# A change to a kernel

A Trainium2 kernel in Tile. Each change is traced through the code before it is run; then its result is given, and at the end why.

## The inputs

From the reference program:

~~~python
kernel_name = 'mk_vit_tower_d1_tok_img256_e98e00'
~~~

The reference program's inputs, by name, type and shape:

~~~text
x: float32 [4, 64, 512, 64]
L0_tok_W: float32 [256, 1152]
L0_attn_Wq: float32 [256, 256]
L0_attn_bq: float32 [256]
L0_attn_Wk: float32 [256, 256]
L0_attn_bk: float32 [256]
L0_attn_Wv: float32 [256, 256]
L0_attn_bv: float32 [256]
L0_attn_decay: float32 [256]
L0_attn_ln1_g: float32 [256]
L0_attn_ln1_b: float32 [256]
L0_attn_W1: float32 [1024, 256]
L0_attn_b1: float32 [1024]
L0_attn_W2: float32 [256, 1024]
L0_attn_b2: float32 [256]
L0_attn_ln2_g: float32 [256]
L0_attn_ln2_b: float32 [256]
L0_ffn_router_w: float32 [8, 256]
L0_ffn_w1: float32 [8, 256, 256]
L0_ffn_b1: float32 [8, 256]
L0_ffn_w2: float32 [8, 256, 256]
L0_ffn_b2: float32 [8, 256]
~~~

## The kernel

This version passes the check below.

~~~python
from contextlib import ExitStack
from itertools import zip_longest
import numpy as np
import concourse.bass as bass
import concourse.tile as tile
from concourse import mybir
from concourse.bass import ts
from concourse.masks import make_identity
from concourse._compat import with_exitstack
F32 = mybir.dt.float32
I32 = mybir.dt.int32
AF = mybir.ActivationFunctionType
ALU = mybir.AluOpType
AX = mybir.AxisListType
P = 128
PATCH, STRIDE = 16, 8
NF = PATCH // 2 + 1
EPS = 1e-5
TERMS = list(range(NF)) + [NF + f for f in range(1, NF - 1)]
BQ, BK, BV, DEC, G1, B1, G2, B2, MB1, EB1 = 0, 2, 4, 6, 8, 10, 12, 14, 16, 24
@with_exitstack
def vit_tower_kernel(
    ctx: ExitStack,
    tc: tile.TileContext,
    x: bass.AP,
    coef: bass.AP,
    wtok: bass.AP,
    wqkv: bass.AP,
    vecs: bass.AP,
    w1: bass.AP,
    w2: bass.AP,
    mb2: bass.AP,
    rw: bass.AP,
    wex: bass.AP,
    route_c: bass.AP,
    out: bass.AP,
):
    nc = tc.nc
    B, NBLK, _, XW = x.shape
    D = wtok.shape[1]
    C = P // 2
    H = w1.shape[1]
    E = rw.shape[1]
    KD, KH = D // P, H // P
    J = STRIDE // 2
    TT = 4
    BLK = TT * P
    U = TT // 2
    NV = 8
    NE = XW // (J * NV) // 2 + 1
    NO = NE - 1
    NT = len(TERMS)
    S = 2 * P
    NW = wex.shape[1]
    NB = B * NBLK
    NTOK = NB * BLK
    RW = D + 4
    FIRST, DIFF, SECOND, NUMBER = D, D + 1, D + 2, D + 3
    PERB = 2 * BLK // S
    FULL = [max(0, PERB * n - (E - 1)) for n in range(NB)]
    FULL.append(PERB * NB + E - 1)
    REG = NTOK + S
    SPARE = E - 1
    ROWS = E * REG + SPARE * S
    KMAX = FULL[NB] - FULL[NB - 1]
    const = ctx.enter_context(tc.tile_pool(name="const", bufs=1))
    xpool = ctx.enter_context(tc.tile_pool(name="xp", bufs=2))
    def load_x(i):
        xb = xpool.tile([P, XW], F32, name="xb")
        nc.sync.dma_start(out=xb, in_=x[i // NBLK, i % NBLK])
        return xb
    weff = const.tile([P, 2 * J, D], F32)
    wsum = const.tile([P, J, D], F32)
    with tc.tile_pool(name="prep", bufs=1) as prep:
        cf = prep.tile([P, 8, NT], F32)
        nc.sync.dma_start(out=cf, in_=coef)
        wf = prep.tile([P, NT, D], F32)
        wv = wtok.rearrange("(r c) d -> c r d", c=C)
        for h in range(2):
            rows = slice(h * C, (h + 1) * C)
            nc.sync.dma_start(out=wf[rows, 0:NF, :], in_=wv[:, 0:NF, :])
            nc.sync.dma_start(out=wf[rows, NF:NT, :], in_=wv[:, NF + 1 : 2 * NF - 1, :])
        xs = {0: load_x(0)}
        eo = prep.tile([P, 2, J, D], F32)
        freq = list(range(NF)) + list(range(1, NF - 1))
        for odd in range(2):
            terms = [r for r in range(NT) if freq[r] % 2 == odd]
            for j in range(J):
                eng = nc.vector
                for r in terms:
                    if r == terms[0]:
                        eng.tensor_scalar(eo[:, odd, j, :], wf[:, r, :], cf[:, j, r : r + 1], None, ALU.mult)
                    else:
                        eng.scalar_tensor_tensor(
                            eo[:, odd, j, :], wf[:, r, :], cf[:, j, r : r + 1], eo[:, odd, j, :], ALU.mult, ALU.add
                        )
            if odd == 0:
                nc.scalar.mul(wsum, eo[:, 0], 2.0)
        nc.vector.tensor_tensor(weff[:, 0:J, :], eo[:, 0], eo[:, 1], ALU.add)
        nc.vector.tensor_tensor(weff[:, J:, :], eo[:, 0], eo[:, 1], ALU.subtract)
    vec = const.tile([P, vecs.shape[1]], F32)
    nc.sync.dma_start(out=vec, in_=vecs)
    wqkv_sb = const.tile([P, 3, KD, D], F32)
    nc.sync.dma_start(out=wqkv_sb, in_=wqkv.rearrange("w (k p) d -> p w k d", p=P))
    w1_sb = const.tile([P, KD, H], F32)
    nc.sync.dma_start(out=w1_sb, in_=w1.rearrange("(k p) h -> p k h", p=P))
    w2_sb = const.tile([P, KH, D], F32)
    nc.sync.dma_start(out=w2_sb, in_=w2.rearrange("(k p) d -> p k d", p=P))
    rw_sb = const.tile([P, KD, E], F32)
    nc.sync.dma_start(out=rw_sb, in_=rw.rearrange("(k p) e -> p k e", p=P))
    mb2_sb = const.tile([P, D], F32)
    nc.sync.dma_start(out=mb2_sb, in_=mb2.partition_broadcast(P))
    rc = const.tile([P, 2, P], F32)
    nc.sync.dma_start(out=rc, in_=route_c)
    ident = const.tile([P, P], F32)
    make_identity(nc, ident)
    mhalf = const.tile([P, 2, TT], F32)
    nc.gpsimd.memset(mhalf, -0.5)
    key0 = const.tile([P, TT, E], F32)
    for e in range(E):
        nc.gpsimd.memset(key0[:, :, e : e + 1], float(E - e))
    tile_f = const.tile([1, KMAX], F32)
    nc.gpsimd.iota(tile_f, pattern=[[1, KMAX]], base=0, channel_multiplier=0, allow_small_or_imprecise_dtypes=True)
    ones_e = const.tile([1, E], F32)
    nc.gpsimd.memset(ones_e, 1.0)
    euler = const.tile([P, TT], F32)
    nc.gpsimd.memset(euler, float(np.e))
    first = const.tile([P, E + 1], F32)
    for e in range(E + 1):
        nc.gpsimd.memset(first[:, e : e + 1], float(e * REG))
    cnt = const.tile([P, E], F32)
    nc.gpsimd.tensor_copy(cnt, first[:, :E])
    taken = const.tile([1, E], F32)
    nc.gpsimd.memset(taken, 0.0)
    none = const.tile([P, 2, RW], F32)
    nc.gpsimd.memset(none, 0.0)
    nc.gpsimd.iota(
        none[:, :, NUMBER : NUMBER + 1].bitcast(I32), pattern=[[1, 2]], base=NTOK, channel_multiplier=2
    )
    dram = ctx.enter_context(tc.tile_pool(name="dram", bufs=1, space=bass.MemoryType.DRAM))
    one = ctx.enter_context(tc.tile_pool(name="one", bufs=1))
    two = ctx.enter_context(tc.tile_pool(name="two", bufs=2))
    three = ctx.enter_context(tc.tile_pool(name="three", bufs=3))
    four = ctx.enter_context(tc.tile_pool(name="four", bufs=4))
    six = ctx.enter_context(tc.tile_pool(name="six", bufs=6))
    five = ctx.enter_context(tc.tile_pool(name="five", bufs=5))
    small = ctx.enter_context(tc.tile_pool(name="small", bufs=2))
    p_mm = ctx.enter_context(tc.tile_pool(name="p_mm", bufs=4, space=bass.MemoryType.PSUM))
    p_tm = ctx.enter_context(tc.tile_pool(name="p_tm", bufs=3, space=bass.MemoryType.PSUM))
    p_sm = ctx.enter_context(tc.tile_pool(name="p_sm", bufs=1, space=bass.MemoryType.PSUM))
    class Norm:
        def __init__(self):
            self.st = small.tile([P, TT, 6], F32, name="st")
            self.mv = small.tile([P, TT, 2], F32, name="mv")
        def stats(self, src, t):
            nc.vector.bn_stats(self.st[:, t, :], src[:, t, :])
            nc.vector.bn_aggr(self.mv[:, t, :], self.st[:, t, :])
        def factors(self, twice=False):
            n = 2 if twice else 1
            self.rstd = small.tile([P, n, TT], F32, name=f"rstd{n}")
            nc.gpsimd.tensor_scalar(self.rstd[:, 0, :], self.mv[:, :, 1], EPS, None, ALU.add)
            if twice:
                nc.gpsimd.tensor_scalar(
                    self.rstd[:, 1, :], self.mv[:, :, 1], 1.0 + EPS, EPS * EPS, ALU.mult, ALU.add
                )
            nc.gpsimd.tensor_tensor(self.rstd, self.rstd, mhalf[:, 0:n, :], ALU.pow)
        def apply(self, dst, src, i=0):
            for t in range(TT):
                nc.vector.tensor_scalar(
                    dst[:, t, :D],
                    src[:, t, :],
                    self.mv[:, t, 0:1],
                    self.rstd[:, i, t : t + 1],
                    ALU.subtract,
                    ALU.mult,
                )
    def to_features(dst, src, g=None, b=None, scan=False):
        for k in range(KD):
            ps = p_mm.tile([P, BLK], F32, name="mm")
            for t in range(TT):
                nc.tensor.transpose(ps[:, ts(t, P)], src[:, t, ts(k, P)], ident)
            if g is None:
                nc.scalar.copy(dst[:, k, :], ps)
            else:
                into = dst[:, k, :]
                if scan:
                    into = into.rearrange("p (u q r) -> p u r q", u=U, r=2)
                    ps = ps.rearrange("p (u r q) -> p u r q", u=U, r=2)
                nc.scalar.activation(
                    into, ps, AF.Identity, bias=vec[:, b + k : b + k + 1], scale=vec[:, g + k : g + k + 1]
                )
    def feature_mm(w, rhs, m):
        ps = p_mm.tile([P, BLK], F32, name="mm")
        for k in range(KD):
            nc.tensor.matmul(ps, lhsT=w[:, k, ts(m, P)], rhs=rhs[:, k, :], start=k == 0, stop=k == KD - 1)
        return ps
    carry = const.tile([P, KD], F32)
    class Block:
        def __init__(self, i):
            self.i = i
        def differences(self, xb):
            self.xb = xb
            ev = xb[:, : J * NV * NE].rearrange("p (j v n) -> p j v n", j=J, v=NV)
            od = xb[:, J * NV * NE :].rearrange("p (j v n) -> p j v n", j=J, v=NV)
            self.xd = one.tile([P, 2, J, NV, NO], F32, name="xd")
            nc.vector.tensor_tensor(self.xd[:, 0], ev[:, :, :, :NO], od, ALU.subtract)
            nc.vector.tensor_tensor(self.xd[:, 1], ev[:, :, :, 1:], od, ALU.subtract)
        def embed(self):
            od = self.xb[:, J * NV * NE :].rearrange("p (j w) -> p j w", j=J)
            xd = self.xd.rearrange("p i j v n -> p i j (v n)")
            self.h = three.tile([P, TT, D], F32, name="h")
            ps = p_tm.tile([P, U, D], F32, name="tm")
            for u in range(U):
                for j in range(J):
                    nc.tensor.matmul(
                        ps[:, u, :], lhsT=od[:, j, ts(u, P)], rhs=wsum[:, j, :], start=j == 0, stop=j == J - 1
                    )
            ms = one.tile([P, U, D], F32, name="ms")
            nc.scalar.copy(ms, ps)
            norm = Norm()
            for u in range(U):
                yield
                ps = p_tm.tile([P, 2, D], F32, name="tm")
                for i in range(2):
                    for j in range(J):
                        nc.tensor.matmul(
                            ps[:, i, :],
                            lhsT=xd[:, i, j, ts(u, P)],
                            rhs=weff[:, i * J + j, :],
                            start=j == 0,
                            stop=j == J - 1,
                        )
                nc.vector.tensor_tensor(
                    self.h[:, ts(u, 2), :], ps, ms[:, u : u + 1, :].to_broadcast([P, 2, D]), ALU.add
                )
                for i in range(2):
                    norm.stats(self.h, 2 * u + i)
            norm.factors(twice=True)
            self.z = one.tile([P, TT, D], F32, name="z")
            self.zz = one.tile([P, TT, D], F32, name="zz")
            norm.apply(self.zz, self.h, 1)
            norm.apply(self.z, self.h, 0)
        def features1(self):
            self.hT = two.tile([P, KD, BLK], F32, name="hT")
            to_features(self.hT, self.zz, G1, B1, scan=True)
        def retention(self, m):
            if m == 0:
                self.kv = one.tile([P, KD, BLK], F32, name="kv")
                self.ret = one.tile([P, KD, BLK], F32, name="ret")
            ks = two.tile([P, BLK], F32, name="ks")
            at = slice(m, m + 1)
            pk = feature_mm(wqkv_sb[:, 1], self.hT, m)
            nc.scalar.activation(ks, pk, AF.Identity, bias=vec[:, BK + m : BK + m + 1])
            pv = feature_mm(wqkv_sb[:, 2], self.hT, m)
            nc.vector.scalar_tensor_tensor(
                self.kv[:, m, :], pv, vec[:, BV + m : BV + m + 1], ks, ALU.add, ALU.mult
            )
            nc.vector.tensor_tensor_scan(
                ks,
                vec[:, DEC + m : DEC + m + 1].to_broadcast([P, BLK]),
                self.kv[:, m, :],
                0.0 if self.i % NBLK == 0 else carry[:, at],
                ALU.mult,
                ALU.add,
            )
            nc.vector.tensor_copy(carry[:, at], ks[:, BLK - 1 : BLK])
            pq = feature_mm(wqkv_sb[:, 0], self.hT, m)
            nc.vector.scalar_tensor_tensor(
                self.ret[:, m, :], pq, vec[:, BQ + m : BQ + m + 1], ks, ALU.add, ALU.mult
            )
        def residual(self):
            norm = Norm()
            for u in range(U):
                ps = p_tm.tile([P, 2, D], F32, name="tm")
                for i in range(2):
                    for k in range(KD):
                        nc.tensor.transpose(
                            ps[:, i, ts(k, P)], self.ret[:, k, u * 2 * P + i : (u + 1) * 2 * P : 2], ident
                        )
                nc.vector.tensor_tensor(self.z[:, ts(u, 2), :], ps, self.z[:, ts(u, 2), :], ALU.add)
                for i in range(2):
                    norm.stats(self.z, 2 * u + i)
            norm.factors()
            self.zz = one.tile([P, TT, D], F32, name="zz")
            norm.apply(self.zz, self.z)
            nc.vector.tensor_tensor(self.h, self.h, self.z, ALU.add)
            nc.vector.tensor_tensor(self.h, self.h, mb2_sb.unsqueeze(1).to_broadcast([P, TT, D]), ALU.add)
        def features2(self):
            self.hT = two.tile([P, KD, BLK], F32, name="hT")
            to_features(self.hT, self.zz, G2, B2)
        def mlp_in(self, m):
            if m == 0:
                self.aT = one.tile([P, KH, BLK], F32, name="aT")
            ps = feature_mm(w1_sb, self.hT, m)
            nc.scalar.activation(self.aT[:, m, :], ps, AF.Relu, bias=vec[:, MB1 + m : MB1 + m + 1])
        def mlp_out(self, u):
            if u == 0:
                self.norm = Norm()
            ps = p_tm.tile([P, 2, D], F32, name="tm")
            for i in range(2):
                for k in range(KH):
                    nc.tensor.matmul(
                        ps[:, i, :],
                        lhsT=self.aT[:, k, ts(u * 2 + i, P)],
                        rhs=w2_sb[:, k, :],
                        start=k == 0,
                        stop=k == KH - 1,
                    )
            nc.vector.tensor_tensor(self.h[:, ts(u, 2), :], ps, self.h[:, ts(u, 2), :], ALU.add)
            for i in range(2):
                self.norm.stats(self.h, u * 2 + i)
            if u == U - 1:
                self.norm.factors()
                self.tok = two.tile([P, TT, RW], F32, name="tok")
                self.norm.apply(self.tok, self.h)
                nc.vector.tensor_tensor(self.h, self.h, self.tok[:, :, :D], ALU.add)
                to = out[ts(self.i, BLK), :].rearrange("(u q r) d -> q u (r d)", q=P, r=2)
                self.stored = nc.sync.dma_start(out=to, in_=self.h.rearrange("p (u r) d -> p u (r d)", r=2))
                unordered("sums", self.stored, ())
                nc.gpsimd.iota(
                    self.tok[:, :, NUMBER : NUMBER + 1].bitcast(I32),
                    pattern=[[2 * P, U], [1, 2]],
                    base=self.i * BLK,
                    channel_multiplier=2,
                )
        def features3(self):
            self.tokT = one.tile([P, KD, BLK], F32, name="tokT")
            to_features(self.tokT, self.tok)
        def logits(self, t):
            if t == 0:
                self.lg = p_sm.tile([P, TT, E], F32, name="sm")
            for k in range(KD):
                nc.tensor.matmul(
                    self.lg[:, t, :],
                    lhsT=self.tokT[:, k, ts(t, P)],
                    rhs=rw_sb[:, k, :],
                    start=k == 0,
                    stop=k == KD - 1,
                )
        def choose(self):
            ps = self.lg
            shape = [P, TT, E]
            def wide(a):
                return a.unsqueeze(2).to_broadcast(shape)
            lg = small.tile(shape, F32, name="lg")
            top = small.tile([P, TT], F32, name="top")
            first_key = self.tok[:, :, FIRST]
            nc.vector.tensor_copy(lg, ps)
            nc.vector.tensor_reduce(top, lg, AX.X, ALU.max)
            nc.vector.tensor_tensor(lg, lg, wide(top), ALU.subtract)
            key = small.tile(shape, F32, name="key")
            self.oh = oh = small.tile([P, 2, TT, E], F32, name="oh")
            nc.vector.scalar_tensor_tensor(key, lg, 0.0, key0, ALU.is_equal, ALU.mult)
            nc.vector.tensor_reduce(first_key, key, AX.X, ALU.max)
            nc.vector.tensor_tensor(oh[:, 0], key, wide(first_key), ALU.is_equal)
            nc.vector.scalar_tensor_tensor(lg, oh[:, 0], -3.0e38, lg, ALU.mult, ALU.add)
            second = small.tile([P, TT], F32, name="second")
            nc.vector.tensor_reduce(second, lg, AX.X, ALU.max)
            nc.vector.tensor_tensor(key, lg, wide(second), ALU.is_equal)
            nc.vector.tensor_tensor(key, key, key0, ALU.mult)
            nc.vector.tensor_reduce(top, key, AX.X, ALU.max)
            nc.vector.tensor_tensor(oh[:, 1], key, wide(top), ALU.is_equal)
            self.both = small.tile(shape, F32, name="both")
            nc.vector.tensor_tensor(self.both, oh[:, 0], oh[:, 1], ALU.add)
            self.ex = small.tile([P, TT], F32, name="ex")
            nc.gpsimd.tensor_tensor(self.ex, euler, second, ALU.pow)
        def place(self):
            oh = self.oh
            ps = p_sm.tile([P, 2, TT, E], F32, name="sm")
            for i in range(2):
                nc.tensor.matmul(ps[:, i], lhsT=rc[:, i, :], rhs=self.both, start=True, stop=True)
            before = small.tile([P, TT, E], F32, name="before")
            nc.vector.tensor_copy(before[:, 0, :], cnt)
            for t in range(TT):
                to = cnt if t == TT - 1 else before[:, t + 1, :]
                nc.vector.tensor_tensor(to, ps[:, 1, t, :], before[:, t, :], ALU.add)
            nc.vector.tensor_tensor(before, ps[:, 0], before, ALU.add)
            nc.vector.tensor_tensor(oh, oh, before.unsqueeze(1).to_broadcast([P, 2, TT, E]), ALU.mult)
            row = small.tile([P, 2, TT], I32, name="row")
            rowf = small.tile([P, 2, TT], F32, name="rowf")
            nc.vector.tensor_reduce(rowf, oh, AX.X, ALU.add)
            nc.vector.tensor_copy(row, rowf)
            share = small.tile([P, TT], F32, name="share")
            nc.vector.tensor_scalar(share, self.ex, 1.0, None, ALU.add)
            nc.vector.reciprocal(share, share)
            nc.vector.tensor_tensor(self.tok[:, :, SECOND], share, self.ex, ALU.mult)
            nc.vector.tensor_tensor(self.tok[:, :, DIFF], share, self.tok[:, :, SECOND], ALU.subtract)
            writes = []
            for t in range(TT):
                for c in range(2):
                    write = nc.gpsimd.indirect_dma_start(
                        out=xbuf,
                        out_offset=bass.IndirectOffsetOnAxis(ap=row[:, c, t : t + 1], axis=0),
                        in_=self.tok[:, t, :],
                        in_offset=None,
                    )
                    unordered("rows", write, ())
                    writes.append(write)
            if self.i == 0:
                spare = xbuf[E * REG :, :].rearrange("(i p c) d -> p i (c d)", i=SPARE, p=P)
                to = none.rearrange("p c d -> p (c d)").unsqueeze(1).to_broadcast([P, SPARE, 2 * RW])
                write = nc.sync.dma_start(out=spare, in_=to)
                unordered("rows", write, ())
                writes.append(write)
                write = nc.sync.dma_start(
                    out=out[NTOK:, :].rearrange("(p c) d -> p c d", p=P), in_=none[:, :, :D]
                )
                unordered("sums", write, ())
            if self.i == NB - 1:
                ends = small.tile([1, E], I32, name="ends")
                nc.vector.tensor_copy(ends, cnt[0:1, :])
                for e in range(E):
                    end = nc.sync.value_load(ends[:, e : e + 1], min_val=e * REG, max_val=e * REG + NTOK)
                    to = xbuf[bass.ds(end, S), :].rearrange("(p c) d -> p c d", p=P)
                    write = nc.sync.dma_start(out=to, in_=none)
                    unordered("rows", write, ())
                    writes.append(write)
            return writes
    def after(what, others):
        for other in others:
            tc.add_manual_dep(
                what.ins,
                other.ins.name,
                mybir.DependencyInfo(mybir.DependencyClass.Sync, mybir.DependencyReason.DATA),
                reason="rows",
            )
    def unordered(name, what, others):
        tc.declare_no_dep(what.ins, group=name, keep=[o.ins for o in others], reason="rows of their own")
        after(what, others)
        tc.add_to_no_dep_group(name, what.ins)
    xbuf = dram.tile([ROWS, RW], F32, name="xbuf")
    def take(n, block, writes):
        k = FULL[n] - FULL[n - 1]
        if not k:
            return
        full = small.tile([1, E], F32, name="full")
        nc.vector.tensor_tensor(full, cnt[0:1, :], first[0:1, :E], ALU.subtract)
        if n == NB:
            nc.vector.tensor_scalar(full, full, float(S - 1), None, ALU.add)
        whole = small.tile([1, E], I32, name="whole")
        nc.vector.tensor_copy(whole, full)
        nc.vector.tensor_scalar(whole, whole, S.bit_length() - 1, None, ALU.arith_shift_right)
        nc.vector.tensor_copy(full, whole)
        nc.vector.tensor_tensor(full, full, taken, ALU.subtract)
        upto = small.tile([1, E + 1], F32, name="upto")
        nc.vector.memset(upto[:, 0:1], 0.0)
        nc.vector.tensor_tensor_scan(upto[:, 1:], ones_e, full, 0.0, ALU.mult, ALU.add)
        base = small.tile([1, E + 1], F32, name="base")
        nc.vector.tensor_tensor(base[:, :E], taken, upto[:, :E], ALU.subtract)
        nc.vector.tensor_scalar(base[:, E:], upto[:, E:], -1.0, None, ALU.mult)
        nc.vector.scalar_tensor_tensor(base, base, float(S), first[0:1, :], ALU.mult, ALU.add)
        step = small.tile([1, E], F32, name="step")
        nc.vector.tensor_tensor(step, base[:, 1:], base[:, :E], ALU.subtract)
        shape = [1, k, E]
        past = small.tile([1, KMAX, E], F32, name="past")[:, :k, :]
        nc.vector.tensor_tensor(
            past,
            tile_f[:, :k].unsqueeze(2).to_broadcast(shape),
            upto[:, 1:].unsqueeze(1).to_broadcast(shape),
            ALU.is_ge,
        )
        table_f = small.tile([1, 2, KMAX], F32, name="table_f")[:, :, :k]
        nc.vector.tensor_reduce(table_f[:, 0, :], past, AX.X, ALU.add)
        nc.vector.tensor_tensor(past, past, step.unsqueeze(1).to_broadcast(shape), ALU.mult)
        nc.vector.tensor_reduce(table_f[:, 1, :], past, AX.X, ALU.add)
        nc.vector.scalar_tensor_tensor(
            table_f[:, 1, :], tile_f[:, :k], float(S), table_f[:, 1, :], ALU.mult, ALU.add
        )
        table = four.tile([1, 2, KMAX], I32, name="table")[:, :, :k]
        nc.vector.tensor_scalar(table[:, 0, :], table_f[:, 0, :], float(P), float((E - 1) * P), ALU.mult, ALU.min)
        nc.vector.tensor_scalar(table[:, 1, :], table_f[:, 1, :], base[:, 0:1], None, ALU.add)
        if n < NB:
            nc.vector.tensor_scalar(upto, upto, float(k), None, ALU.min)
            nc.vector.tensor_tensor(taken, taken, upto[:, 1:], ALU.add)
            nc.vector.tensor_tensor(taken, taken, upto[:, :E], ALU.subtract)
        for t in range(k):
            tiles.append(Tile(table, t, block, writes if t == 0 else []))
    AHEAD = 4
    tiles = []
    added = []
    class Tile:
        def __init__(self, table, t, block, writes):
            self.table, self.t, self.block, self.writes = table, t, block, writes
        def load(self):
            t = self.t
            wrow = nc.sync.value_load(self.table[:, 0, t : t + 1], min_val=0, max_val=(E - 1) * P)
            row = nc.sync.value_load(self.table[:, 1, t : t + 1], min_val=0, max_val=ROWS - S)
            self.xg = six.tile([P, 2, RW], F32, name="xg")
            read = nc.sync.dma_start(
                out=self.xg, in_=xbuf[bass.ds(row, S), :].rearrange("(c p) d -> p c d", p=P)
            )
            unordered("rows", read, self.writes)
            self.w = five.tile([P, NW], F32, name="w")
            nc.sync.dma_start(out=self.w, in_=wex[bass.ds(wrow, P), :])
        def turn(self):
            ps = p_mm.tile([P, KD, 2, P], F32, name="mm")
            for k in range(KD):
                for c in range(2):
                    nc.tensor.transpose(ps[:, k, c, :], self.xg[:, c, ts(k, P)], ident)
            self.xT = two.tile([P, KD, S], F32, name="xT")
            nc.scalar.copy(self.xT, ps.rearrange("p k c q -> p k (c q)"))
        def enter(self):
            self.ge = two.tile([P, KD, S], F32, name="ge")
            ps = p_mm.tile([P, KD, S], F32, name="mm")
            for m in range(KD):
                for k in range(KD):
                    nc.tensor.matmul(
                        ps[:, m, :],
                        lhsT=self.w[:, k * D + m * P : k * D + (m + 1) * P],
                        rhs=self.xT[:, k, :],
                        start=k == 0,
                        stop=k == KD - 1,
                    )
            for m in range(KD):
                nc.scalar.activation(
                    self.ge[:, m, :], ps[:, m, :], AF.Gelu, bias=self.w[:, 5 * D + m : 5 * D + m + 1]
                )
        def leave(self):
            w = self.w
            ps = p_tm.tile([P, 2, D], F32, name="tm")
            for c in range(2):
                for k in range(KD):
                    nc.tensor.matmul(
                        ps[:, c, :],
                        lhsT=self.ge[:, k, ts(c, P)],
                        rhs=w[:, (2 + k) * D : (3 + k) * D],
                        start=k == 0,
                        stop=k == KD - 1,
                    )
            share = small.tile([P, 2], F32, name="tile_share")
            tag = w[:, 5 * D + KD : 5 * D + KD + 1]
            nc.vector.scalar_tensor_tensor(
                share, self.xg[:, :, FIRST], tag, self.xg[:, :, DIFF], ALU.is_equal, ALU.mult
            )
            nc.vector.tensor_tensor(share, share, self.xg[:, :, SECOND], ALU.add)
            y = two.tile([P, 2, D], F32, name="y")
            nc.vector.tensor_tensor(y, ps, w[:, 4 * D : 5 * D].unsqueeze(1).to_broadcast([P, 2, D]), ALU.add)
            for c in range(2):
                nc.vector.tensor_scalar(y[:, c, :], y[:, c, :], share[:, c : c + 1], None, ALU.mult)
            before = added[-2:] + [self.block.stored]
            for c in range(2):
                add = nc.gpsimd.indirect_dma_start(
                    out=out,
                    out_offset=bass.IndirectOffsetOnAxis(
                        ap=self.xg[:, c, NUMBER : NUMBER + 1].bitcast(I32), axis=0
                    ),
                    in_=y[:, c, :],
                    in_offset=None,
                    compute_op=ALU.add,
                )
                unordered("sums", add, before)
                added.append(add)
    at = dict(load=0, turn=0, enter=0, leave=0)
    def advance(what, upto):
        while at[what] < min(upto, len(tiles)):
            getattr(tiles[at[what]], what)()
            at[what] += 1
    def expert_step():
        n = at["enter"]
        advance("load", n + AHEAD)
        advance("turn", n + 2)
        advance("enter", n + 1)
        advance("leave", n)
    blocks = [Block(i) for i in range(NB)]
    LEFT = 12
    def slot(left=LEFT):
        if len(tiles) - at["enter"] > left:
            expert_step()
    MANUAL = {
        mybir.EngineType.SP,
        mybir.EngineType.PE,
        mybir.EngineType.DVE,
        mybir.EngineType.Activation,
    }
    with tc.manual_schedule(engines=MANUAL):
        xs[1] = load_x(1)
        blocks[0].differences(xs.pop(0))
        for i in range(NB + 2):
            new = blocks[i] if i < NB else None
            mid = blocks[i - 1] if 1 <= i <= NB else None
            old = blocks[i - 2] if i >= 2 else None
            embed = new.embed() if new else iter(())
            next(embed, None)
            if mid:
                mid.features2()
            next(embed, None)
            if old:
                old.features3()
            next(embed, None)
            slot(LEFT if new else 0)
            for m in range(KH):
                if mid:
                    mid.mlp_in(m)
                if old and m < TT:
                    old.logits(m)
                if m == TT - 1:
                    slot(LEFT if new else 0)
                    if old:
                        old.choose()
                if new and m == KH - 2:
                    new.features1()
            if not mid:
                slot(0)
            if old:
                take(old.i + 1, old, old.place())
            if i + 1 < NB:
                blocks[i + 1].differences(xs.pop(i + 1))
                if i + 2 < NB:
                    xs[i + 2] = load_x(i + 2)
            if new:
                for m in range(KD):
                    new.retention(m)
                slot()
            if mid:
                mid.mlp_out(0)
            if new:
                new.residual()
                slot()
            if mid:
                mid.mlp_out(1)
            if mid and not new:
                slot(0)
                slot(0)
        while at["leave"] < len(tiles):
            expert_step()
def _dft():
    t = np.arange(PATCH)[:, None]
    f = np.arange(NF)[None, :]
    a = 2 * np.pi * ((t * f) % PATCH) / PATCH
    full = np.concatenate([np.cos(a), -np.sin(a)], axis=1) / np.sqrt(PATCH)
    full = full[:, TERMS].reshape(2, 2, 4, len(TERMS)).transpose(1, 0, 2, 3).reshape(2, 8, len(TERMS))
    return np.ascontiguousarray(np.repeat(full, 64, axis=0).astype(np.float32))
def _experts(w1, w2, b1, b2):
    E, D, _ = w1.shape
    parts = [w.reshape(E, -1, P, D).transpose(0, 2, 1, 3).reshape(E, P, -1) for w in (w1, w2)]
    tag = np.repeat(np.arange(E, 0, -1, dtype=np.float32)[:, None, None], P, axis=1)
    parts += [np.repeat(b2[:, None, :], P, axis=1), b1.reshape(E, -1, P).transpose(0, 2, 1), tag]
    return np.concatenate(parts, axis=2).reshape(E * P, -1)
def _segments(x):
    B, C, T, V = x.shape
    x = np.concatenate([x, np.repeat(x[:, :, -1:], STRIDE, axis=2)], axis=2)
    x = x.reshape(B, C, T // STRIDE + 1, 2, STRIDE // 2, V // 8, 8).transpose(0, 5, 3, 1, 4, 6, 2)
    parts = [x[..., 0::2], x[..., 1::2]]
    parts = [p.reshape(B, V // 8, 2 * C, -1) for p in parts]
    return np.concatenate(parts, axis=3)
def kernel(**inputs):
    import concourse.bacc as bacc
    from concourse.bass_utils import run_bass_kernel_spmd
    a = {k.removeprefix("L0_"): np.asarray(v) for k, v in inputs.items()}
    def columns(v):
        return v.reshape(-1, P).T
    vecs = [
        columns(a[n])
        for n in (
            "attn_bq",
            "attn_bk",
            "attn_bv",
            "attn_decay",
            "attn_ln1_g",
            "attn_ln1_b",
            "attn_ln2_g",
            "attn_ln2_b",
            "attn_b1",
            "ffn_b1",
        )
    ]
    given = {
        "x": _segments(a["x"]),
        "coef": _dft(),
        "wtok": a["tok_W"].T,
        "wqkv": np.stack([a["attn_Wq"].T, a["attn_Wk"].T, a["attn_Wv"].T]),
        "vecs": np.concatenate(vecs, axis=1),
        "w1": a["attn_W1"].T,
        "w2": a["attn_W2"].T,
        "mb2": a["attn_b2"],
        "rw": a["ffn_router_w"].T,
        "wex": _experts(a["ffn_w1"], a["ffn_w2"], a["ffn_b1"], a["ffn_b2"]),
        "route_c": np.stack([np.triu(np.ones((P, P)), 1), np.ones((P, P))], axis=1).astype(np.float32),
    }
    B, C, T, V = a["x"].shape
    nc = bacc.Bacc("TRN2", target_bir_lowering=False, num_devices=1)
    arrays, args = {}, []
    for name, v in given.items():
        arrays[f"in_{name}"] = np.ascontiguousarray(v)
        args.append(nc.dram_tensor(f"in_{name}", v.shape, F32, kind="ExternalInput").ap())
    n, D = B * V * (T // STRIDE), a["tok_W"].shape[0]
    shape = (n + 256, D)
    args.append(nc.dram_tensor("out_0", shape, F32, kind="ExternalOutput").ap())
    with tile.TileContext(nc) as tc:
        vit_tower_kernel(tc, *args)
    r = run_bass_kernel_spmd(nc, [arrays], core_ids=[0])
    return np.asarray(r.results[0]["out_0"])[:n].reshape(B, -1, D)
~~~

## The check

Each version is built for the chip and then run in the instruction-level simulator with its race detector on. The run must end, and the outputs must be finite and agree with the reference within bounds. A version can fail by a data race, a semaphore race, a deadlock, NaN or inf, wrong values, a read of memory that it has not written, or a refusal by the build. The simulator fills memory that was never written with NaN and refuses most reads of bytes that still belong to an earlier tile. Tile gives a tile its slot at its first write; tiles of one tag take their slots in the order in which the code first writes them, while other ready work may be reordered; a deadlock over slots is found when the kernel is built.

## Change 1, to the kernel above

~~~diff
--- before.py
+++ after.py
@@ -9,6 +9,7 @@
 from concourse._compat import with_exitstack
 F32 = mybir.dt.float32
 I32 = mybir.dt.int32
+U16 = mybir.dt.uint16
 AF = mybir.ActivationFunctionType
 ALU = mybir.AluOpType
 AX = mybir.AxisListType
@@ -311,14 +312,18 @@
                 self.norm.stats(self.h, u * 2 + i)
             if u == U - 1:
                 self.norm.factors()
-                self.tok = two.tile([P, TT, RW], F32, name="tok")
+                self.tok = one.tile([P, TT, D], F32, name="tok")
                 self.norm.apply(self.tok, self.h)
-                nc.vector.tensor_tensor(self.h, self.h, self.tok[:, :, :D], ALU.add)
+                nc.vector.tensor_tensor(self.h, self.h, self.tok, ALU.add)
+                self.row = two.tile([P, TT, RW], I32, name="row")
+                halves = self.tok.rearrange("p t d -> p (t d)").bitcast(U16).rearrange("p (t d i) -> p t d i", t=TT, i=2)
+                for i in range(2):
+                    nc.scalar.copy(self.row.bitcast(U16)[:, :, i * D : (i + 1) * D], halves[:, :, :, 1 - i])
                 to = out[ts(self.i, BLK), :].rearrange("(u q r) d -> q u (r d)", q=P, r=2)
                 self.stored = nc.sync.dma_start(out=to, in_=self.h.rearrange("p (u r) d -> p u (r d)", r=2))
                 unordered("sums", self.stored, ())
                 nc.gpsimd.iota(
-                    self.tok[:, :, NUMBER : NUMBER + 1].bitcast(I32),
+                    self.row[:, :, NUMBER : NUMBER + 1],
                     pattern=[[2 * P, U], [1, 2]],
                     base=self.i * BLK,
                     channel_multiplier=2,
@@ -344,7 +349,7 @@
                 return a.unsqueeze(2).to_broadcast(shape)
             lg = small.tile(shape, F32, name="lg")
             top = small.tile([P, TT], F32, name="top")
-            first_key = self.tok[:, :, FIRST]
+            first_key = self.row.bitcast(F32)[:, :, FIRST]
             nc.vector.tensor_copy(lg, ps)
             nc.vector.tensor_reduce(top, lg, AX.X, ALU.max)
             nc.vector.tensor_tensor(lg, lg, wide(top), ALU.subtract)
@@ -372,34 +377,34 @@
             before = small.tile([P, TT, E], F32, name="before")
             nc.vector.tensor_copy(before[:, 0, :], cnt)
             for t in range(TT):
-                to = cnt if t == TT - 1 else before[:, t + 1, :]
-                nc.vector.tensor_tensor(to, ps[:, 1, t, :], before[:, t, :], ALU.add)
+                upto = cnt if t == TT - 1 else before[:, t + 1, :]
+                nc.vector.tensor_tensor(upto, ps[:, 1, t, :], before[:, t, :], ALU.add)
             nc.vector.tensor_tensor(before, ps[:, 0], before, ALU.add)
             nc.vector.tensor_tensor(oh, oh, before.unsqueeze(1).to_broadcast([P, 2, TT, E]), ALU.mult)
-            row = small.tile([P, 2, TT], I32, name="row")
+            to = small.tile([P, 2, TT], I32, name="to")
             rowf = small.tile([P, 2, TT], F32, name="rowf")
             nc.vector.tensor_reduce(rowf, oh, AX.X, ALU.add)
-            nc.vector.tensor_copy(row, rowf)
+            nc.vector.tensor_copy(to, rowf)
             share = small.tile([P, TT], F32, name="share")
             nc.vector.tensor_scalar(share, self.ex, 1.0, None, ALU.add)
             nc.vector.reciprocal(share, share)
-            nc.vector.tensor_tensor(self.tok[:, :, SECOND], share, self.ex, ALU.mult)
-            nc.vector.tensor_tensor(self.tok[:, :, DIFF], share, self.tok[:, :, SECOND], ALU.subtract)
+            nc.vector.tensor_tensor(self.row.bitcast(F32)[:, :, SECOND], share, self.ex, ALU.mult)
+            nc.vector.tensor_tensor(self.row.bitcast(F32)[:, :, DIFF], share, self.row.bitcast(F32)[:, :, SECOND], ALU.subtract)
             writes = []
             for t in range(TT):
                 for c in range(2):
                     write = nc.gpsimd.indirect_dma_start(
                         out=xbuf,
-                        out_offset=bass.IndirectOffsetOnAxis(ap=row[:, c, t : t + 1], axis=0),
-                        in_=self.tok[:, t, :],
+                        out_offset=bass.IndirectOffsetOnAxis(ap=to[:, c, t : t + 1], axis=0),
+                        in_=self.row[:, t, :],
                         in_offset=None,
                     )
                     unordered("rows", write, ())
                     writes.append(write)
             if self.i == 0:
                 spare = xbuf[E * REG :, :].rearrange("(i p c) d -> p i (c d)", i=SPARE, p=P)
-                to = none.rearrange("p c d -> p (c d)").unsqueeze(1).to_broadcast([P, SPARE, 2 * RW])
-                write = nc.sync.dma_start(out=spare, in_=to)
+                zeros = none.rearrange("p c d -> p (c d)").unsqueeze(1).to_broadcast([P, SPARE, 2 * RW])
+                write = nc.sync.dma_start(out=spare, in_=zeros.bitcast(I32))
                 unordered("rows", write, ())
                 writes.append(write)
                 write = nc.sync.dma_start(
@@ -411,8 +416,8 @@
                 nc.vector.tensor_copy(ends, cnt[0:1, :])
                 for e in range(E):
                     end = nc.sync.value_load(ends[:, e : e + 1], min_val=e * REG, max_val=e * REG + NTOK)
-                    to = xbuf[bass.ds(end, S), :].rearrange("(p c) d -> p c d", p=P)
-                    write = nc.sync.dma_start(out=to, in_=none)
+                    pad = xbuf[bass.ds(end, S), :].rearrange("(p c) d -> p c d", p=P)
+                    write = nc.sync.dma_start(out=pad, in_=none.bitcast(I32))
                     unordered("rows", write, ())
                     writes.append(write)
             return writes
@@ -428,7 +433,7 @@
         tc.declare_no_dep(what.ins, group=name, keep=[o.ins for o in others], reason="rows of their own")
         after(what, others)
         tc.add_to_no_dep_group(name, what.ins)
-    xbuf = dram.tile([ROWS, RW], F32, name="xbuf")
+    xbuf = dram.tile([ROWS, RW], I32, name="xbuf")
     def take(n, block, writes):
         k = FULL[n] - FULL[n - 1]
         if not k:
@@ -485,20 +490,20 @@
             t = self.t
             wrow = nc.sync.value_load(self.table[:, 0, t : t + 1], min_val=0, max_val=(E - 1) * P)
             row = nc.sync.value_load(self.table[:, 1, t : t + 1], min_val=0, max_val=ROWS - S)
-            self.xg = six.tile([P, 2, RW], F32, name="xg")
-            read = nc.sync.dma_start(
-                out=self.xg, in_=xbuf[bass.ds(row, S), :].rearrange("(c p) d -> p c d", p=P)
-            )
+            self.xh = six.tile([P, 2 * KD, S], U16, name="xh")
+            rows = xbuf[bass.ds(row, S), :]
+            read = nc.sync.dma_start(out=self.xh, in_=rows.bitcast(U16)[:, : 2 * D], transpose=True)
             unordered("rows", read, self.writes)
             self.w = five.tile([P, NW], F32, name="w")
             nc.sync.dma_start(out=self.w, in_=wex[bass.ds(wrow, P), :])
+            self.xg = six.tile([P, 2, RW - D], I32, name="xg")
+            read = nc.sync.dma_start(out=self.xg, in_=rows[:, D:].rearrange("(c p) d -> p c d", p=P))
+            unordered("rows", read, self.writes)
         def turn(self):
-            ps = p_mm.tile([P, KD, 2, P], F32, name="mm")
-            for k in range(KD):
-                for c in range(2):
-                    nc.tensor.transpose(ps[:, k, c, :], self.xg[:, c, ts(k, P)], ident)
             self.xT = two.tile([P, KD, S], F32, name="xT")
-            nc.scalar.copy(self.xT, ps.rearrange("p k c q -> p k (c q)"))
+            halves = self.xT.rearrange("p k s -> p (k s)").bitcast(U16).rearrange("p (k s i) -> p k s i", k=KD, i=2)
+            for i in range(2):
+                nc.scalar.copy(halves[:, :, :, 1 - i], self.xh[:, i * KD : (i + 1) * KD, :])
         def enter(self):
             self.ge = two.tile([P, KD, S], F32, name="ge")
             ps = p_mm.tile([P, KD, S], F32, name="mm")
@@ -530,9 +535,9 @@
             share = small.tile([P, 2], F32, name="tile_share")
             tag = w[:, 5 * D + KD : 5 * D + KD + 1]
             nc.vector.scalar_tensor_tensor(
-                share, self.xg[:, :, FIRST], tag, self.xg[:, :, DIFF], ALU.is_equal, ALU.mult
+                share, self.xg.bitcast(F32)[:, :, FIRST - D], tag, self.xg.bitcast(F32)[:, :, DIFF - D], ALU.is_equal, ALU.mult
             )
-            nc.vector.tensor_tensor(share, share, self.xg[:, :, SECOND], ALU.add)
+            nc.vector.tensor_tensor(share, share, self.xg.bitcast(F32)[:, :, SECOND - D], ALU.add)
             y = two.tile([P, 2, D], F32, name="y")
             nc.vector.tensor_tensor(y, ps, w[:, 4 * D : 5 * D].unsqueeze(1).to_broadcast([P, 2, D]), ALU.add)
             for c in range(2):
@@ -542,7 +547,7 @@
                 add = nc.gpsimd.indirect_dma_start(
                     out=out,
                     out_offset=bass.IndirectOffsetOnAxis(
-                        ap=self.xg[:, c, NUMBER : NUMBER + 1].bitcast(I32), axis=0
+                        ap=self.xg[:, c, NUMBER - D : NUMBER - D + 1], axis=0
                     ),
                     in_=y[:, c, :],
                     in_offset=None,
~~~

### Trace

1. The diff, in order.
 - New dtype name `U16`.
 - `mlp_out`: `tok` moves from pool `two` ([P, TT, RW]) to pool `one` ([P, TT, D]). New I32 tile `row` in `two`, filled by two ScalarE copies of 16-bit halves. The iota writes `row`.
 - `choose`, `place`: FIRST, SECOND and DIFF go into `row.bitcast(F32)`. The index tile becomes `to` in `small`, and local names change. The scatter sends `self.row`.
 - The spare and padding writes use `none` seen as I32, and `xbuf` becomes I32.
 - `load`: `xg` shrinks to [P, 2, 4] I32. New `xh` [P, 2*KD, S] U16 in `six` is filled by a transposing DMA.
 - `turn`: the PE transposes and the `mm` tile go, and two ScalarE copies interleave the halves into `xT`.
 - `leave`: indices are shifted by D, and the scatter index comes from the I32 `xg`.

2. Sizes. `MB1, EB1 = 16, 24` gives KH = 8 and H = 1024. G1 to B1 spans 2 columns, so KD = 2 and D = 256. RW = 260, S = 256, BLK = 512, TT = 4. FIRST = 256 and NUMBER = 259. `xd` is sliced with `ts(u, P)` over `(v n)`, so NO = 32, NE = 33 and XW = 2080.

3. Bit layout on the sending side. `halves` is [P, 4, 256, 2] u16, where index 0 is the low half of a little-endian word. For i = 0, `halves[:, :, :, 1]` (high) goes to u16 columns 0..255 of `row`. For i = 1 the low half goes to 256..511. Together they fill 512 u16, which is words 0..255 of each 260-word row. Words 256..259 are FIRST (tensor_reduce), DIFF, SECOND (`place`) and NUMBER (iota). Every word has a writer before the scatter in `place`, so no part of `row` reaches `xbuf` unwritten.

4. Does ScalarE keep a 16-bit pattern intact? The Trainium skill's ScalarE page gives fp32 internal compute. A u16 is an integer up to 65535, below 2^24, so conversion in and back is exact. It is read as an integer and not as bf16, so no NaN pattern arises. Both operands lie in SBUF, so the PSUM narrow-write rule does not apply. Starts are multiples of 2 bytes. Access patterns are [P, 4, 256] on both sides, with step 2 on the source. This closes.

5. Receiving side. The source is `rows.bitcast(U16)[:, :512]`, which is 256 rows of 512 u16 with pitch 520. The destination is [128, 4, 256]. Column block b = i*KD + k on partition p is u16 column b*128 + p. For b = 0, 1 these are high halves of features 0..127 and 128..255; b = 2, 3 are the low halves. `turn` writes `xh[:, 0:2, :]` to half index 1 and `xh[:, 2:4, :]` to index 0. So xT[p, k, s] is feature k*128 + p of row s, bit for bit. The old `xT` had column c*128 + q for row (c p), that is row c*128 + q, which is the same order. `xg` keeps `(c p) d -> p c d`, so `ge[:, k, ts(c, P)]` and `share[:, c]` refer to the same row.

6. Is the transposing DMA legal? The DMA page asks for HWDGE, an SBUF destination, a 2-byte dtype, a partition dimension that is a multiple of 16, 32-byte alignment and no compute. It is issued by `nc.sync` with u16 on both sides; 256 rows and 512 columns are multiples of 16 and 128, and the tile is 2048 bytes per partition. There is no accumulate and no cast. Its dtype row names "2-byte (bf16, fp16) only"; u16 is 2-byte, and a transpose moves bytes. The start is register-held through `bass.ds(row, S)`, and the bitcast must scale that offset from words to halves. How the builder does this is not printed. It is the main residual doubt.

7. Could two transposing streams overlap? The skill warns that streams from different queues corrupt each other. All transposes here are issued from SP, and no GpSimd gather transposes. There is one stream and no remote traffic, so the hang case is absent too.

8. Order on `xbuf`. Both reads are passed to `unordered("rows", read, self.writes)`. For t = 0 the list holds the 8 scatters plus, for block 0, the spare write, and for the last block the E pads. The transposing read carries those waits, and so does the `xg` read. For t > 0 the list is empty. SP is in `MANUAL`, so its order is the written one, and a later read is issued only after the t = 0 read got past its wait. Those waits are on full completion of the writes, so the data has landed. Later blocks scatter into other rows, because `take` picks only full tiles before the end. A transposing read covers exactly its S rows. No unordered pair appears.

9. Slots of `xh` and `xg`, six each. Step n loads to tile n + 3, turns to n + 1, enters n, leaves n - 1. When tile 6 loads (n = 3), it needs tile 0's slot, whose `turn` and `leave` were written by n = 1. For `w`, five slots, tile 5 (n = 2) needs tile 0, left at n = 1. The `w` DMA now stands between two reads on SP. Its wait is on an already-written leave, so it closes no cycle. For the last trip the load stops at `len(tiles)`.

10. Slots of `tok`, now one. Block 0's `tok` is written in iteration 1 at `mlp_out(1)` and read there by the h add and both copies. In iteration 2 it is read by `features3` at the top. Block 1's `tok` is first written at the end of iteration 2. No reader of block 0's `tok` follows that write: `choose`, `place` and the scatters use `row`. `row` has two slots. Block 2's `row`, at the end of iteration 3, takes block 0's, whose scatters were written in iteration 2. Closed.

11. Engine cycle? The ACT copies into `row` wait on `norm.apply` on DVE, which waits on Pool `factors`, which waits on earlier `stats`. The copies in `turn` wait on `xh`, whose load was written two steps earlier or at the start of the same step. That load waits on scatters already written. All waits point backwards in written order, so there is no deadlock.

12. Names. In `place` the tile `to` would be overwritten by loop locals, but those are now `upto`, `zeros` and `pad`, and all 8 scatters use `to` as the tile. `row` in `load` is a register value, separate from `self.row`. All `xbuf` transfers are I32 to I32 except the transpose, which is U16 to U16. `none[:, :, :D]` to `out` stays F32. No HWDGE cast is left behind.

13. Space. Growth is 4096 B from `tok` plus 12288 + 192 - 12480 = 0 B from `xh`/`xg`, before padding. In words: xp 4160, const about 10010, one 12800, two 8224, three 3072, w 6415, six 3120, small and table about 1150. That is about 48950 words or 191 KiB (E near 8), against about 208 KiB. It fits. PSUM does not grow, since `turn` only drops its `mm` tile.

14. Unwritten data. `xT` halves 0 and 1 are both written before the matmuls in `enter` read `xT`. Tail rows of a tile come from the pads or spare rows, all 260 words of them. `none` is fully written by memset and iota.

15. Weighing. Bits, order, slots and space all close. The riskiest new access is the register-addressed transposing read of `xbuf`. Its data order is closed by `unordered("rows", read, self.writes)` and its layout by `self.xh[:, i * KD : (i + 1) * KD, :]`. What remains is a possible builder refusal or mis-scaling of that form, which no printed line shows. The forecast is a pass.

Verdict before the run: it passes the check (chance of passing: 70 in 100).

### Result

The version passed the check. It also gave the right result on a Trainium2 chip.

## Why change 1 passed

A near version produced NaN or inf:

~~~text
NonfiniteError: row_615 has 55 nan elements, 0.16526442307692307%
~~~

From that version to this one (the hunks that bear on the fault; 8 others are left out):

~~~diff
--- before.py
+++ after.py
@@ -316,5 +316,5 @@
                 self.norm.apply(self.tok, self.h)
                 nc.vector.tensor_tensor(self.h, self.h, self.tok, ALU.add)
-                self.row = two.tile([P, TT, RW], F32, name="row")
+                self.row = two.tile([P, TT, RW], I32, name="row")
                 halves = self.tok.rearrange("p t d -> p (t d)").bitcast(U16).rearrange("p (t d i) -> p t d i", t=TT, i=2)
                 for i in range(2):
@@ -434,5 +434,5 @@
         after(what, others)
         tc.add_to_no_dep_group(name, what.ins)
-    xbuf = dram.tile([ROWS, RW], F32, name="xbuf")
+    xbuf = dram.tile([ROWS, RW], I32, name="xbuf")
     def take(n, block, writes):
         k = FULL[n] - FULL[n - 1]
~~~

The new format packs two 16-bit halves of different features into one 4-byte word. `halves[:, :, :, 1 - i]` with i = 1 fills words 128 to 255 of each row with low mantissa halves, whose bits are close to arbitrary. Read as fp32, about one such word in 256 has an all-ones exponent.

The near version typed those words F32. Its message counts 55 NaN as 0.16526442307692307%, so 33280 elements were checked. That is 128 × 260, the size of `self.row[:, t, :]`, the scatter's source. Low halves fill 128 × 128 = 16384 words, which predicts about 64 NaN. The message names only `row_615`, so the scatter is the likely reader.

`self.row = two.tile([P, TT, RW], I32, name="row")` keeps this right, with `xbuf` also I32 so the packed rows are never presented as floats. Only FIRST, DIFF and SECOND are viewed with `bitcast(F32)`, and they hold real floats. The transposing read uses U16, and `xT` becomes F32 only once both halves are joined. That the simulator refuses NaN in a float-typed operand when it is read, here likely the scatter's source, comes from the message, not a skill page. The copies preserve bits: both sides are U16, and u16 values would be exact in fp32 compute too.

The trace in hindsight. The forecast was right. Steps 3 to 5 decided it by tracing the bits. The NaN risk was only half closed: step 4 clears the u16 copies, and step 12 notes "I32 to I32" without saying that packed halves seen as F32 hold NaN.

Step 8 is false where it says "For t = 0 the list holds the 8 scatters plus, for block 0, the spare write". With PERB = 4 and step 13's "E near 8", FULL[1] = max(0, 4 - 7) = 0. `take` then returns at `if not k:`, so block 0's list reaches no tile. No read names block 0's scatters or the spare write as a dependency, so the step's "No unordered pair appears" does not follow from the lists it cites; the run passed, but the trace did not show why. Step 11 has a small slip: if tile 2 exists at step 0, it is loaded there and turned at step 1, one step later rather than two. That wait still points backwards.

The space sum recounts to 48951 words, about 191 KiB. Step 6 rested on unseen builder behaviour and step 13 on a guessed E. The result settles that the register-addressed U16 transpose builds and reads correctly.

To carry over. When a change packs pieces of floats into words and moves them through tiles or DRAM, check the dtype of every operand that carries the packed words: an integer type avoids the simulator's non-finite check, a float type can trip it.
